# Two-layer attention and mixture-of-experts forward pass over 4096 tokens

A Trainium2 kernel in raw Bass, and a series of changes to it. Each change is traced through the code, then its result is given.

Each engine runs its own program, ordered against the others by semaphores, over 8 chunks of 512 tokens. Stage 0 projects q, k and v; each attention layer then runs 16 rounds, one per batch and group of four heads, with PE scores, ACT exponentials and PE value products accumulated in bank[0]. The first attention layer is causal and clips its exponentials, while the second is full and subtracts row maxima. After each attention layer an end stage normalises the residual, picks the top two experts in sc8, runs the experts through hid and normalises again. SP moves q and k through DRAM scratch and stores the output, Pool stages v and computes rstd, and Chain.link makes an engine wait for its own last instruction.

## The inputs

The reference program's inputs, by name, type and shape:

~~~text
L0_attn_x: float32 [4, 1024, 128]
L0_attn_Wqkv: float32 [384, 128]
L0_attn_Wout: float32 [128, 128]
L0_ffn_Wg: float32 [8, 128]
L0_ffn_W1: float32 [8, 256, 128]
L0_ffn_W2: float32 [8, 256, 128]
L0_ffn_W3: float32 [8, 128, 256]
L1_attn_w_qkv: float32 [384, 128]
L1_attn_w_out: float32 [128, 128]
L1_attn_b_out: float32 [128]
L1_ffn_rW1: float32 [128, 256]
L1_ffn_rb1: float32 [256]
L1_ffn_rW2: float32 [256, 4]
L1_ffn_rb2: float32 [4]
L1_ffn_We1: float32 [4, 128, 512]
L1_ffn_be1: float32 [4, 512]
L1_ffn_We2: float32 [4, 512, 128]
L1_ffn_be2: float32 [4, 128]
~~~

## The kernel

This version passes the check below. Parts that the changes do not touch are left out, as marked.

~~~python
from contextlib import ExitStack
import numpy as np
import concourse.bass as bass
from concourse import mybir
ALU = mybir.AluOpType
ACT = mybir.ActivationFunctionType
AXX = mybir.AxisListType.X
F32 = mybir.dt.float32
F32R = mybir.dt.float32r
U32 = mybir.dt.uint32
P = 128
B, T, D, H = 4, 1024, 128, 16
DK = D // H
NTOK = B * T
CH = 512
TPC = CH // P
CPB = T // CH
KT = T // P
NT = NTOK // P
HG = 4
G = H // HG
NG = B * G
SLOT = 32
E0, F0 = 8, 256
E1, F1 = 4, 512
NH = E0 * F0 // P
assert NH == E1 * F1 // P
SCALE = float(DK) ** -0.5
CLIP = 10.0
EPS = 1e-5
NS = 2
def steps_of(causal):
    out = []
    for qc in range(CPB):
        for kt in range(KT if not causal else (qc + 1) * TPC):
            for hp in range(HG // 2):
                q0 = max(qc * CH, kt * P) if causal else qc * CH
                out.append([qc, kt, hp, q0, (qc + 1) * CH - q0, False])
        out[-1][5] = True
    return out
# ... lines 41 to 72 left out
    def spare_base(self, i):
        return self.jobs0 + len(self.turn) + self.jobs * (i - 1)
    def max_jobs_at(self, s):
        if self.causal or s < 4:
            return range(0)
        return range(min(3 * (s - 4), self.max_jobs), min(3 * (s - 3), self.max_jobs))
class Chain:
    def __init__(self, eng, sem):
        self.eng, self.sem, self.base, self.n = eng, sem, 0, 0
    def at(self, base):
        self.base, self.n = base, 0
    def link(self, ins, apart=None):
        self.n += 1
        ins.then_inc(self.sem, 1)
        self.eng.wait_ge(self.sem, self.base + self.n)
        if apart is not None:
            self.eng.sem_inc(apart, 1)
def build_program(nc, d, out):
    with ExitStack() as ctx:
        def sb(name, shape, dt=F32):
            return ctx.enter_context(nc.sbuf_tensor(name, shape, dt))
        def sem(name):
            return ctx.enter_context(nc.semaphore(name))
        bank = [ctx.enter_context(nc.psum_tensor(f"bank{i}", [P, CH], F32)) for i in range(4)]
        score = [ctx.enter_context(nc.psum_tensor(f"score{i}", [P, 2, CH], F32)) for i in range(NS)]
# ... lines 98 to 159 left out
        q_scr = [nc.dram_tensor(f"q_scr{n}", [B, 4, P, T], F32, kind="Internal").ap() for n in range(2)]
        k_scr = [nc.dram_tensor(f"k_scr{n}", [B, 4, P, T], F32, kind="Internal").ap() for n in range(2)]
# ... lines 162 to 214 left out
        CONSTS = [(ident, "ident"), (den_pick, "den_pick"), (tri, "tri"), (expert_row, "expert_row"),
                  (iota8, "iota8"), (w_qkv0, "w_qkv0"), (w_o[0], "w_o0"), (w_o[1], "w_o1")]
        WEIGHTS = [(w_qkv1, "w_qkv1"), (rope_a, "rope_a"), (rope_b, "rope_b"), (wg, "wg"), (w1, "w1"),
                   (w2, "w2"), (w3, "w3"), (rw1, "rw1"), (rb1, "rb1"), (rw2, "rw2"), (we1, "we1"),
                   (be1, "be1"), (we2, "we2"), (be2, "be2")]
        ALL_CONSTS = 16 * (len(CONSTS) + 1)
        ALL_W = 16 * (len(WEIGHTS) + 2)
        x_tiles = d["x"].rearrange("(t p) c -> p t c", p=P)
        out_tiles = out.rearrange("(t p) c -> p t c", p=P)
        def bg(i):
            return i // G, i % G
        def pe_max_job(pe, L, i, p, m):
            qt, j, half = m // (HG * 2), m // 2 % HG, m % 2
            pe.wait_ge(L.smax_free, i * L.max_jobs + m + 1)
            r = slice(SLOT * j, SLOT * j + 3 * DK)
            nc.tensor.matmul(bank[1 + m % 2][:, :], q_st[p][r, qt * P:(qt + 1) * P],
                             k_st[p][r, half * CH:(half + 1) * CH],
                             start=True, stop=True).then_inc(L.smax_ready, 1)
        def pe_turn(pe, L, i, half, job):
            if half == 0:
                pe.wait_ge(L.negmax_ready, i + 1)
            pe.wait_ge(L.spare_free, job + 1)
            for t in range(TPC):
                last = nc.tensor.transpose(bank[3][0:2 * HG, t * P:(t + 1) * P],
                                           negmax2[:, half * TPC + t, :], ident[:, :])
            last.then_inc(L.spare_ready, 1)
        def pe_norm(pe, L, chunk, job):
            pe.wait_ge(L.o_saved, chunk + 1)
            pe.wait_ge(L.spare_free, job + 1)
            nc.tensor.matmul(bank[3][:, :], den_pick[:, :], o_sb[:, :], start=True,
                             stop=True).then_inc(L.spare_ready, 1)
        def pe_proj(pe, L, chunk, job, g):
            pe.wait_ge(L.on_ready, chunk + 1)
            pe.wait_ge(L.spare_free, job + 1)
            for t in range(TPC):
                last = nc.tensor.matmul(bank[3][:, t * P:(t + 1) * P], o_n[:, t * P:(t + 1) * P],
                                        w_o[L.n][:, g, :], start=True, stop=True)
            last.then_inc(L.spare_ready, 1)
        def pe_scores(pe, L, i, p, s):
            qc, kt, hp, q0, w, _ = L.steps[s]
            pe.wait_ge(L.exp_done, i * L.S + s + 1)
            for a in range(2):
                j = 2 * hp + a
                r = slice(SLOT * j, SLOT * j + L.k_rows)
                last = nc.tensor.matmul(score[s % NS][:, a, 0:w], k_st[p][r, kt * P:(kt + 1) * P],
                                        q_st[p][r, q0:q0 + w], start=True, stop=True)
            last.then_inc(L.scores_ready, 1)
        def pe_round(pe, L, i, p, prev, nxt):
            b, g = bg(i)
            if L.causal:
                pe.wait_ge(L.stacks_loaded[p], 16 * 2 * HG * (i // 2 + 1))
            else:
                pe.wait_ge(L.aug_loaded[p], 16 * 2 * (i // 2 + 1))
            pe.wait_ge(L.v_staged, i + 1)
            job = 0 if prev else None
            base = L.spare_base(i) if prev else len(L.turn)
            pe_scores(pe, L, i, p, 0)
            for s, (qc, kt, hp, q0, w, last_step) in enumerate(L.steps):
# ... lines 273 to 276 left out
                else:
                    pe.wait_ge(L.exp_done, NS + i * L.S + s + 1)
                if kt == 0 and hp == 0:
                    pe.wait_ge(L.o_free, CPB * i + qc + 1)
                for a in range(2):
                    j = 2 * hp + a
                    last = nc.tensor.matmul(bank[0][SLOT * j:SLOT * (j + 1), q0 - qc * CH:q0 - qc * CH + w],
                                            v_st[p][:, kt, j, :], probs[s % NS][:, a, 0:w],
                                            start=(kt == 0), stop=(s + 2 > L.last[qc]))
                last.then_inc(L.pv_done, 1)
                if nxt:
                    if s == 4 and not L.causal:
                        pe.wait_ge(L.stacks_loaded[1 - p], 16 * 2 * HG * ((i + 1) // 2 + 1))
                    for m in L.max_jobs_at(s):
                        pe_max_job(pe, L, i + 1, 1 - p, m)
# ... lines 292 to 303 left out
        def pe_attention(pe, L):
            pe.wait_ge(L.stacks_loaded[0], 16 * 2 * HG)
            if not L.causal:
                for m in range(L.max_jobs):
# ... lines 308 to 318 left out
        def act_exp(act, L, i, s):
            w = L.steps[s][4]
            act.wait_ge(L.scores_ready, i * L.S + s + 1)
            act.wait_ge(L.pv_done, i * L.S + s + 1)
            nc.scalar.activation(probs[s % NS][:, :, 0:w], score[s % NS][:, :, 0:w], ACT.Exp,
                                 scale=SCALE).then_inc(L.exp_done, 1)
        def act_turn(act, L, half, job):
            act.wait_ge(L.spare_ready, job + 1)
            nc.scalar.activation(negmax_t[:, half * CH:(half + 1) * CH], bank[3][0:2 * HG, :],
                                 ACT.Copy).then_inc(L.spare_free, 1)
        def act_round(act, L, i, p, prev, nxt):
            base = (L.spare_base(i) + 4) if prev else len(L.turn) + 2
            act_exp(act, L, i, 0)
            for s in range(L.S):
                if s + 1 < L.S:
                    act_exp(act, L, i, s + 1)
                if nxt and s in L.turn:
                    h = L.turn.index(s)
                    if h == 0:
                        act.wait_ge(L.aug_loaded[p], 32 * (i // 2 + 1))
                    act_turn(act, L, h, base + h)
        def act_attention(act, L):
            if not L.causal:
                act_turn(act, L, 0, 0)
                act_turn(act, L, 1, 1)
            act_round(act, L, 0, 0, False, True)
            with act.Fori(0, NG // 2 - 1) as u:
                act_round(act, L, 2 * u + 1, 1, True, True)
                act_round(act, L, 2 * u + 2, 0, True, True)
            act_round(act, L, NG - 1, 1, True, False)
        def dve_clip(dve, L, i, s):
            qc, kt, hp, q0, w, _ = L.steps[s]
            dve.wait_ge(L.exp_done, NS + i * L.S + s + 1)
            e = probs[s % NS]
            diagonal = q0 == kt * P
            ins = nc.vector.tensor_scalar(e[:, :, 0:w], e[:, :, 0:w], float(np.exp(-CLIP)),
                                          float(np.exp(CLIP)), ALU.max, ALU.min)
            if diagonal:
                dve_chain[0].link(ins)
                ins = nc.vector.tensor_tensor(e[:, :, 0:P], e[:, :, 0:P],
                                              tri[:, None, :].broadcast_to([P, 2, P]), ALU.mult)
            ins.then_inc(L.clip_done, 1)
        def dve_save_o(dve, L, i, qc):
            dve.wait_ge(L.pv_done, NS + i * L.S + L.last[qc] + 1)
            ins = nc.vector.tensor_copy(o_sb[:, :], bank[0][:, :])
            ins.then_inc(L.o_free, 1)
        dve_chain = [None]
        def dve_norm(dve, L, chunk, job):
            dve.wait_ge(L.spare_ready, job + 1)
            dve_chain[0].link(nc.vector.reciprocal(o_rcp[:, :], bank[3][:, :]))
            dve.sem_inc(L.spare_free, 1)
            dve.wait_ge(L.o_saved, chunk + 1)
            nc.vector.tensor_tensor(o_n[:, :], o_sb[:, :], o_rcp[:, :], ALU.mult).then_inc(L.on_ready, 1)
        def dve_proj(dve, L, job, tile):
            dve.wait_ge(L.spare_ready, job + 1)
            xv = x_tm[:, bass.ds(tile, TPC), :]
            nc.vector.tensor_tensor(xv, xv, bank[3][:, :].rearrange("p (t c) -> p t c", c=D),
                                    ALU.add).then_inc(L.spare_free, 1)
        def dve_max_job(dve, L, i, m):
            qt, j, half = m // (HG * 2), m // 2 % HG, m % 2
            dve.wait_ge(L.smax_ready, i * L.max_jobs + m + 1)
            nc.vector.tensor_reduce(negmax_h[:, qt, j, half:half + 1], bank[1 + m % 2][:, :], AXX, ALU.max,
                                    negate=True).then_inc(L.smax_free, 1)
        def dve_negmax(dve, L, i):
            dve.wait_ge(L.smax_free, NS + (i + 1) * L.max_jobs)
            c = dve_chain[0]
            c.link(nc.vector.tensor_tensor(negmax[:, :, :], negmax_h[:, :, :, 0], negmax_h[:, :, :, 1], ALU.min))
            c.link(nc.vector.tensor_copy(negmax2[:, :, 0:HG].bitcast(F32R), negmax[:, :, :]))
            nc.vector.tensor_tensor(negmax2[:, :, HG:2 * HG].bitcast(F32R), negmax[:, :, :],
                                    negmax2[:, :, 0:HG], ALU.subtract).then_inc(L.negmax_ready, 1)
        def links(L, prev, nxt):
            n = (1 if prev else 0) + 1 + (2 if nxt and not L.causal else 0)
            return n + (sum(x[3] == x[1] * P for x in L.steps) if L.causal else 0)
        def dve_round(dve, L, i, prev, nxt):
# ... lines 393 to 397 left out
            for s, (qc, kt, hp, q0, w, last_step) in enumerate(L.steps):
                if L.causal and s + 1 < L.S:
                    dve_clip(dve, L, i, s + 1)
                if last_step:
                    dve.wait_ge(L.pv_done, NS + i * L.S + s + 1)
                    if qc == 1 or prev:
                        dve.wait_ge(L.on_ready, CPB * i + qc)
                    nc.vector.tensor_copy(o_sb[:, :], bank[0][:, :]).then_inc(L.o_saved, 1)
                    dve.wait_ge(L.o_saved, CPB * i + qc + 1)
                    dve.sem_inc(L.o_free, 1)
                if nxt:
# ... lines 409 to 420 left out
        def dve_attention(dve, L):
            c = dve_chain[0] = Chain(dve, L.chain)
            total = 0
            if not L.causal:
                for m in range(L.max_jobs):
                    dve_max_job(dve, L, 0, m)
                dve_negmax(dve, L, 0)
                total = 2
            c.at(total)
            dve_round(dve, L, 0, False, True)
            total += links(L, False, True)
            assert c.base + c.n == total
            per = links(L, True, True)
            with dve.Fori(0, NG // 2 - 1) as u:
                for k in range(2):
                    c.at(total + (2 * u + k) * per)
                    dve_round(dve, L, 2 * u + 1 + k, True, True)
                    assert c.n == per
            total += (NG - 2) * per
            c.at(total)
            dve_round(dve, L, NG - 1, True, False)
            end = L.spare_base(NG - 1) + 4
            dve_norm(dve, L, CPB * NG - 1, end)
            dve_proj(dve, L, end + 1, (B - 1) * KT + TPC)
        def pool_stage_v(pool, L, i, p):
            b, g = bg(i)
            pool.wait_ge(L.pv_done, NS + i * L.S - L.S if isinstance(i, int) else NS + (i - 1) * L.S)
            nc.gpsimd.tensor_copy(v_st[p][:, :, :, 0:DK],
                                  v_all[:, bass.ds(b * KT, KT), bass.ds(g * HG * DK, HG * DK)].rearrange(
                                      "p t (j c) -> p t j c", c=DK)).then_inc(L.v_staged, 1)
        def sp_load_stacks(sp, L, i, p):
            b, g = bg(i)
            for scr, st, terms in ((k_scr, k_st, 4), (q_scr, q_st, 4 if L.causal else 3)):
                for j in range(HG):
                    src = scr[L.n][bass.ds(b, 1), 0:terms, bass.ds(g * HG * DK + j * DK, DK), :]
                    sp.dma_start(st[p][SLOT * j:SLOT * j + terms * DK, :].bitcast(F32),
                                 src.rearrange("b t c n -> (b t) c n")).then_inc(L.stacks_loaded[p], 16)
        def sp_load_aug(sp, L, i, p):
            sp.wait_ge(L.spare_free, 1 + (len(L.turn) if isinstance(i, int) and i == 0
                                          else L.spare_base(i)))
            for k in range(2):
                r = 3 * DK + k
                sp.dma_start(q_st[p][r:r + SLOT * (HG - 1) + 1:SLOT, :].bitcast(F32),
                             negmax_t[k * HG:(k + 1) * HG, :].bitcast(F32)).then_inc(L.aug_loaded[p], 16)
        def sp_attention(sp, L):
            sp_load_stacks(sp, L, 0, 0)
# ... lines 467 to 471 left out
            with sp.Fori(0, NG // 2 - 1) as u:
                for k in range(2):
                    i = 2 * u + 2 + k
                    sp.wait_ge(L.pv_done, NS + (i - 1) * L.S)
                    sp_load_stacks(sp, L, i, k)
                    if not L.causal:
                        sp_load_aug(sp, L, i, k)
        def pool_attention(pool, L):
            for i in range(2):
                nc.gpsimd.tensor_copy(v_st[i][:, :, :, 0:DK],
                                      v_all[:, 0:KT, i * HG * DK:(i + 1) * HG * DK].rearrange(
                                          "p t (j c) -> p t j c", c=DK)).then_inc(L.v_staged, 1)
            with pool.Fori(0, NG // 2 - 1) as u:
                for k in range(2):
                    i = 2 * u + 2 + k
                    pool.wait_ge(L.pv_done, NS + (i - 1) * L.S)
                    b, g = bg(i)
                    nc.gpsimd.tensor_copy(v_st[k][:, :, :, 0:DK],
                                          v_all[:, bass.ds(b * KT, KT), bass.ds(g * HG * DK, HG * DK)].rearrange(
                                              "p t (j c) -> p t j c", c=DK)).then_inc(L.v_staged, 1)
        def pe_turn_tiles(dst, src):
            for t in range(TPC):
                last = nc.tensor.transpose(dst[:, t * P:(t + 1) * P], src[:, t, :], ident[:, :])
            return last
        def pe_qkv(pe, st, c, w, x, rope):
            n = 4 if rope else 2
            for a in range(n):
                last = nc.tensor.matmul(hbank[a], w[:, a, :], x[:, :], start=True, stop=True)
            for t in range(TPC):
                last = nc.tensor.matmul(bank[0][:, t * P:(t + 1) * P], x[:, t * P:(t + 1) * P], w[:, n, :],
                                        start=True, stop=True)
            last.then_inc(st.qkv_ready, 1)
        def sp_store_halves(sp, st, n, c, b, hh):
            sp.wait_ge(st.halves_lo, 2 * (c + 1))
            sp.wait_ge(st.halves_hi, 2 * (c + 1))
            for a, scr, order in ((0, q_scr, "hhll" if n == 0 else "hhl"), (1, k_scr, "hlhl" if n == 0 else "hlh")):
                for t, what in enumerate(order):
                    src = qk_hi[a] if what == "h" else qk_lo[a]
                    dst = scr[n][bass.ds(b, 1), t, :, hh * CH:(hh + 1) * CH].rearrange("b c n -> (b c) n")
                    sp.dma_start(dst, src[:, :].bitcast(F32)).then_inc(st.stored, 16)
        STORES = [8 * 16, 6 * 16]
        def dve_layernorm(dve, c_, x, o, pool_wait, pool_sig, val):
            for t in range(TPC):
                ins = nc.vector.bn_stats(st6[:, t, :], x[:, t, :])
            c_.link(ins, apart)
            for t in range(TPC):
                ins = nc.vector.bn_aggr(mv[:, t, :], st6[:, t, :])
            ins.then_inc(pool_wait, 1)
            dve.wait_ge(pool_wait, val)
            dve.wait_ge(pool_sig, val)
            for t in range(TPC):
                ins = nc.vector.tensor_scalar(o[:, t, :], x[:, t, :], mv[:, t, 0:1], rstd[:, t:t + 1],
                                              ALU.subtract, ALU.mult)
            return ins
        def pool_rstd(pool, pc, wait, sig, val):
            pool.wait_ge(wait, val)
            pool.sem_inc(apart_pool, 1)
            pc.link(nc.gpsimd.tensor_scalar(rstd[:, :], mv[:, :, 1], EPS, None, ALU.add))
            nc.gpsimd.tensor_tensor(rstd[:, :], rstd[:, :], mhalf[:, :], ALU.pow).then_inc(sig, 1)
        HPC = NH
        def pe_ffn_h(pe, st, c, n, layer):
            pe.wait_ge(st.s_done, c * HPC + n + 1)
            if layer == 0:
                pe.wait_ge(st.u_done, c * HPC + n + 1)
                e, f = n // 2, n % 2
                nc.tensor.matmul(hbank[n % 2], w1[:, e, f * P:(f + 1) * P], xt[0][:, :], start=True, stop=True)
# ... lines 538 to 544 left out
        def pe_ffn(pe, st, c, layer):
            w = w3 if layer == 0 else we2
            pe_ffn_h(pe, st, c, 0, layer)
            for n in range(HPC):
                if n + 1 < HPC:
                    pe_ffn_h(pe, st, c, n + 1, layer)
                pe.wait_ge(st.hid_ready, c * HPC + n + 1)
                nc.tensor.matmul(bank[0][:, :], w[:, n, :], hid[n % 2][:, :], start=(n == 0),
                                 stop=(layer == 0 and n == HPC - 1)).then_inc(st.y_done, 1)
            if layer == 1:
                nc.tensor.matmul(bank[0][:, :], be2[:, :], gate_t[0:E1, :], start=False,
                                 stop=True).then_inc(st.y_done, 1)
        YPC = [HPC, HPC + 1]
        def experts(layer):
            return E0 if layer == 0 else E1
        def pe_end_stage(pe, st, c, layer, hh):
            pe.wait_ge(st.norm, c + 1)
            pe.wait_ge(st.done, c + 1)
            pe_turn_tiles(bank[3], xs[0]).then_inc(st.x_turned, 1)
            pe.wait_ge(st.xt_ready, c + 1)
            if layer == 0:
# ... lines 566 to 599 left out
        def act_end_stage(act, st, c, layer, hh):
            act.wait_ge(st.x_turned, c + 1)
            nc.scalar.activation(xt[0][:, :], bank[3][:, :], ACT.Copy).then_inc(st.xt_ready, 1)
            if layer == 1:
                act.wait_ge(st.h_ready, c * (HPC + 1) + 1)
                for f in range(2):
                    last = nc.scalar.activation(rh[:, f, :], hbank[f], ACT.Gelu, bias=rb1[:, f:f + 1])
# ... lines 607 to 610 left out
            else:
                nc.scalar.activation(e_sm[:, :, :], sc8[:, :, 0:E1], ACT.Exp).then_inc(st.gate_exp, 1)
            act.wait_ge(st.gates_turned, c + 1)
            nc.scalar.activation(gate_t[:, :], bank[2][0:8, :], ACT.Copy).then_inc(st.gate_t, 1)
            n_e = experts(layer)
            for e in range(n_e):
                act.wait_ge(st.gbc_ready, c * n_e + e + 1)
                nc.scalar.activation(gate_bc[:, e, :], bank[1 + e % 2][:, :], ACT.Copy).then_inc(st.gbc_saved, 1)
            for n in range(HPC):
                act.wait_ge(st.h_ready, (c * HPC + n + 1) if layer == 0 else (c * (HPC + 1) + n + 2))
                if n >= 2:
                    act.wait_ge(st.hid_ready, c * HPC + n - 1)
                if layer == 0:
                    nc.scalar.activation(act_s[n % 2][:, :], hbank[n % 2], ACT.Silu).then_inc(st.s_done, 1)
                else:
                    nc.scalar.activation(act_s[n % 2][:, :], hbank[n % 2], ACT.Gelu,
                                         bias=be1[:, n:n + 1]).then_inc(st.s_done, 1)
            act.wait_ge(st.y_done, (c + 1) * YPC[layer])
            nc.scalar.activation(y_sb[:, :], bank[0][:, :], ACT.Copy).then_inc(st.y_saved, 1)
            if layer == 0:
                act.wait_ge(st.xt2_turned, c + 1)
                nc.scalar.activation(xt[1][:, :], bank[3][:, :], ACT.Copy).then_inc(st.xt2_ready, 1)
                for a in range(2):
                    act.wait_ge(st.rot_sum, 2 * c + a + 1)
                    nc.scalar.activation(qk_hi[a][:, :], rot[2 * a][:, :], ACT.Copy).then_inc(st.halves_hi, 1)
        LINKS = [12, 14]
        def dve_gates(dve, ch, st, c, layer):
            dve.wait_ge(st.router_in, c + 1)
            if layer == 0:
                ch.link(nc.vector.tensor_copy(sc8[:, :, :], bank[1][:, 0:TPC * 8].rearrange("p (t e) -> p t e", e=8)), apart)
            else:
                lg = bank[1][:, 0:TPC * E1].rearrange("p (t e) -> p t e", e=E1)
                ch.link(nc.vector.tensor_tensor(sc8[:, :, 0:E1], lg, rb2[:, None, :].broadcast_to([P, TPC, E1]), ALU.add))
                ch.link(nc.vector.tensor_reduce(lead[:, :], sc8[:, :, 0:E1], AXX, ALU.max))
                nc.vector.tensor_tensor(sc8[:, :, 0:E1], sc8[:, :, 0:E1],
                                        lead[:, :, None].broadcast_to([P, TPC, E1]),
                                        ALU.subtract).then_inc(st.gate_pre, 1)
                dve.wait_ge(st.gate_exp, c + 1)
                ch.link(nc.vector.tensor_reduce(lead[:, :], e_sm[:, :, :], AXX, ALU.add))
                ch.link(nc.vector.reciprocal(lead[:, :], lead[:, :]))
                ch.link(nc.vector.tensor_tensor(sc8[:, :, 0:E1], e_sm[:, :, :],
                                                lead[:, :, None].broadcast_to([P, TPC, E1]), ALU.mult), apart)
            for t in range(TPC):
                ins = nc.vector.max(mx8[:, t, :], sc8[:, t, :])
            ch.link(ins, apart)
            for t in range(TPC):
                ins = nc.vector.max_index(ix8[:, t, :], mx8[:, t, :], sc8[:, t, :])
            ch.link(ins)
            ch.link(nc.vector.tensor_copy(ixf[:, :, :], ix8[:, :, :]))
            if layer == 0:
                nc.vector.tensor_tensor(lead[:, :], mx8[:, :, 1], mx8[:, :, 0], ALU.subtract).then_inc(st.gate_pre, 1)
                dve.wait_ge(st.gate_exp, c + 1)
                ch.link(nc.vector.tensor_scalar(p12[:, 0, :], p12[:, 1, :], 1.0, None, ALU.add))
                ch.link(nc.vector.reciprocal(p12[:, 0, :], p12[:, 0, :]))
                ch.link(nc.vector.tensor_tensor(p12[:, 1, :], p12[:, 1, :], p12[:, 0, :], ALU.mult))
            else:
                ch.link(nc.vector.tensor_copy(p12[:, :, :], mx8[:, :, 0:2].rearrange("p t k -> p k t")))
            for t in range(TPC):
                for k in range(2):
                    ins = nc.vector.tensor_scalar(gts[:, k, t, :], iota8[:, :], ixf[:, t, k:k + 1],
                                                  p12[:, k, t:t + 1], ALU.is_equal, ALU.mult)
            ch.link(ins)
            nc.vector.tensor_tensor(gts[:, 0, :, :], gts[:, 0, :, :], gts[:, 1, :, :], ALU.add).then_inc(st.gates, 1)
        def dve_rope_halves(dve, st, c, hh):
            dve.wait_ge(st.qkv_ready, c + 1)
            for a in range(2):
                nc.vector.tensor_tensor(rot[2 * a][:, :], hbank[2 * a], rope_a[:, hh * CH:(hh + 1) * CH], ALU.mult)
                nc.vector.tensor_tensor(rot[2 * a + 1][:, :], hbank[2 * a + 1], rope_b[:, hh * CH:(hh + 1) * CH],
                                        ALU.mult).then_inc(st.rot_done, 1)
        def dve_end_stage(dve, st, c, layer, hh, tile):
            ch = dve_chain[0]
            dve.wait_ge(st.done, c + 1)
            xv = x_tm[:, bass.ds(tile, TPC), :]
            dve.sem_inc(apart, 1)
            if layer == 1:
                ch.link(nc.vector.tensor_tensor(res[:, :, :], xv, b_o1[:, None, :].broadcast_to([P, TPC, D]), ALU.add))
            else:
                ch.link(nc.vector.tensor_copy(res[:, :, :], xv))
            dve_layernorm(dve, ch, res, xs[0], st.stats, st.rstd, c + 1).then_inc(st.norm, 1)
            dve_gates(dve, ch, st, c, layer)
            n_e = experts(layer)
            dve.wait_ge(st.gbc_saved, NS + (c + 1) * n_e)
            for n in range(HPC):
                e = n * n_e // HPC
                dve.wait_ge(st.s_done, NS + c * HPC + n + 1)
                if n >= 2:
                    dve.wait_ge(st.y_done, c * YPC[layer] + n - 1)
                if layer == 0:
                    nc.vector.tensor_tensor(lin_u[n % 2][:, :], hbank[2 + n % 2], gate_bc[:, e, :],
                                            ALU.mult).then_inc(st.u_done, 1)
                    dve.wait_ge(st.u_done, NS + c * HPC + n + 1)
                    nc.vector.tensor_tensor(hid[n % 2][:, :], act_s[n % 2][:, :], lin_u[n % 2][:, :],
                                            ALU.mult).then_inc(st.hid_ready, 1)
                else:
                    nc.vector.tensor_tensor(hid[n % 2][:, :], act_s[n % 2][:, :], gate_bc[:, e, :],
                                            ALU.mult).then_inc(st.hid_ready, 1)
            dve.wait_ge(st.y_turned, c + 1)
            ch.link(nc.vector.tensor_tensor(res[:, :, :], xs[0][:, :, :],
                                            bank[3][:, :].rearrange("p (t c) -> p t c", c=D), ALU.add))
            dve_layernorm(dve, ch, res, xs[1], st.stats2, st.rstd2, c + 1).then_inc(st.norm2, 1)
            if layer == 0:
                dve.wait_ge(st.norm2, c + 1)
                dve.sem_inc(apart, 1)
                nc.vector.tensor_copy(xv, xs[1][:, :, :]).then_inc(st.x_kept, 1)
                dve_rope_halves(dve, st, c, hh)
                nc.vector.tensor_copy(v_all[:, bass.ds(tile, TPC), :],
                                      bank[0][:, :].rearrange("p (t c) -> p t c", c=D)).then_inc(st.v_saved, 1)
                for a in range(2):
                    dve.wait_ge(st.halves_hi, 2 * c + a + 1)
                    nc.vector.tensor_tensor(qk_lo[a][:, :], rot[2 * a][:, :], qk_hi[a][:, :].bitcast(F32),
                                            ALU.subtract).then_inc(st.halves_lo, 1)
        def pool_end_stage(pool, pc, st, c, layer):
            pool_rstd(pool, pc, st.stats, st.rstd, c + 1)
            pool_rstd(pool, pc, st.stats2, st.rstd2, c + 1)
            if layer == 0:
                for a in range(2):
                    pool.wait_ge(st.rot_done, 2 * c + a + 1)
                    nc.gpsimd.tensor_tensor(rot[2 * a][:, :], rot[2 * a][:, :], rot[2 * a + 1][:, :],
                                            ALU.add).then_inc(st.rot_sum, 1)
        @block.sync
        def _(sp):
            for t, name in CONSTS:
                sp.dma_start(t[tuple(slice(None) for _ in t.shape)], d[name]).then_inc(const_loaded, 16)
            sp.dma_start(x_tm[:, :, :], x_tiles).then_inc(const_loaded, 16)
            for t, name in WEIGHTS:
                sp.dma_start(t[tuple(slice(None) for _ in t.shape)], d[name]).then_inc(w_loaded, 16)
            sp.dma_start(b_o1[:, :], d["b_o1"].broadcast_to([P, D])).then_inc(w_loaded, 16)
            sp.dma_start(rb2[:, :], d["rb2"].broadcast_to([P, E1])).then_inc(w_loaded, 16)
            sp.wait_ge(fills, 4)
            for b in range(B):
                for hh in range(2):
                    sp.dma_start(k_scr[1][b, 3, :, hh * CH:(hh + 1) * CH],
                                 gate_bc[:, 0, :]).then_inc(ones_stored, 16)
            sp.wait_ge(ones_stored, 16 * 2 * B)
            st = stages[0]
            with sp.Fori(0, B) as b:
                for hh in range(2):
                    c = 2 * b + hh
                    sp.wait_ge(st.x_turned, c + 1)
                    sp.dma_start(xs[0][:, :, :], x_tiles[:, bass.ds(c * TPC, TPC), :]).then_inc(st.x_in, 16)
                    sp_store_halves(sp, st, 0, c, b, hh)
            sp.wait_ge(st.stored, STORES[0] * 2 * B)
            sp_attention(sp, layers[0])
            st = stages[1]
            with sp.Fori(0, B) as b:
                for hh in range(2):
                    c = 2 * b + hh
                    sp_store_halves(sp, st, 1, c, b, hh)
                    sp.wait_ge(st.stored, STORES[1] * (c + 1))
                    sp.wait_ge(st.v_saved, c + 1)
                    sp.wait_ge(st.x_kept, c + 1)
                    sp.sem_inc(st.done, 1)
            sp_attention(sp, layers[1])
            st = stages[2]
            with sp.Fori(0, 2 * B) as c:
                sp.wait_ge(st.norm2, c + 1)
                sp.dma_start(out_tiles[:, bass.ds(c * TPC, TPC), :], xs[1][:, :, :]).then_inc(st.stored, 16)
                sp.wait_ge(st.stored, 16 * (c + 1))
                sp.sem_inc(st.done, 1)
        @block.gpsimd
        def _(pool):
            nc.gpsimd.memset(gate_bc[:, 0, :], 1.0).then_inc(fills, 1)
            for p in range(2):
                nc.gpsimd.memset(v_st[p][:, :, :, :], 1.0).then_inc(fills, 1)
            nc.gpsimd.memset(mhalf[:, :], -0.5).then_inc(fills, 1)
            pool.wait_ge(stages[0].v_saved, 2 * B)
            pool_attention(pool, layers[0])
            pc = Chain(pool, stages[1].pool_chain)
            with pool.Fori(0, 2 * B) as c:
                pc.at(2 * c)
                pool_end_stage(pool, pc, stages[1], c, 0)
            pool.wait_ge(stages[1].v_saved, 2 * B)
            pool.wait_ge(layers[0].pv_done, NS + NG * layers[0].S)
            pool_attention(pool, layers[1])
            pc = Chain(pool, stages[2].pool_chain)
            with pool.Fori(0, 2 * B) as c:
                pc.at(2 * c)
                pool_end_stage(pool, pc, stages[2], c, 1)
        @block.scalar
        def _(act):
            act.wait_ge(const_loaded, ALL_CONSTS)
            st = stages[0]
            with act.Fori(0, 2 * B) as c:
                act.wait_ge(st.x_turned, c + 2)
                nc.scalar.activation(xt[0][:, :], bank[3][:, :], ACT.Copy).then_inc(st.xt_ready, 1)
                act.wait_ge(st.qkv_ready, c + 1)
                act.wait_ge(st.done, c + 1)
                for a in range(2):
                    nc.scalar.activation(qk_hi[a][:, :], hbank[a], ACT.Copy).then_inc(st.halves_hi, 1)
# ... lines 800 to 807 left out
        def _(dve):
            for L in layers:
                dve.sem_inc(L.exp_done, NS)
                dve.sem_inc(L.pv_done, NS)
                dve.sem_inc(L.o_free, 1)
                dve.sem_inc(L.spare_free, 1)
                dve.sem_inc(L.smax_free, NS)
            for st in stages[1:]:
                dve.sem_inc(st.s_done, NS)
                dve.sem_inc(st.gbc_saved, NS)
                dve.sem_inc(st.done, 1)
            dve.sem_inc(stages[1].u_done, NS)
            dve.sem_inc(stages[0].x_turned, 1)
            dve.sem_inc(stages[0].done, 1)
            dve.wait_ge(const_loaded, ALL_CONSTS)
            dve.wait_ge(fills, 4)
            st = stages[0]
            with dve.Fori(0, 2 * B) as c:
                dve.wait_ge(st.qkv_ready, c + 1)
                for a in range(2):
                    dve.wait_ge(st.halves_hi, 2 * c + a + 1)
                    nc.vector.tensor_tensor(qk_lo[a][:, :], hbank[a], qk_hi[a][:, :].bitcast(F32),
                                            ALU.subtract).then_inc(st.halves_lo, 1)
                nc.vector.tensor_copy(v_all[:, bass.ds(c * TPC, TPC), :],
                                      bank[0][:, :].rearrange("p (t c) -> p t c", c=D)).then_inc(st.v_saved, 1)
                dve.wait_ge(st.stored, STORES[0] * (c + 1))
                dve.wait_ge(st.v_saved, c + 1)
                dve.sem_inc(st.done, 1)
            dve_attention(dve, layers[0])
            dve.wait_ge(w_loaded, ALL_W)
            dve.wait_ge(layers[0].spare_free, 1 + layers[0].spare_base(NG - 1) + 6)
            ch = dve_chain[0] = Chain(dve, stages[1].chain)
            with dve.Fori(0, B) as b:
                for hh in range(2):
                    c = 2 * b + hh
                    ch.at(c * LINKS[0])
                    dve_end_stage(dve, stages[1], c, 0, hh, c * TPC)
                    assert ch.n == LINKS[0], ch.n
            dve_attention(dve, layers[1])
            dve.wait_ge(layers[1].spare_free, 1 + layers[1].spare_base(NG - 1) + 6)
            ch = dve_chain[0] = Chain(dve, stages[2].chain)
            ch.link(nc.vector.memset(sc8[:, :, E1:8], -1.0))
            with dve.Fori(0, 2 * B) as c:
                ch.at(1 + c * LINKS[1])
                dve_end_stage(dve, stages[2], c, 1, 0, c * TPC)
                assert ch.n == LINKS[1], ch.n
        @block.tensor
        def _(pe):
            pe.wait_ge(const_loaded, ALL_CONSTS)
            pe.wait_ge(fills, 4)
            st = stages[0]
            with pe.Fori(0, 2 * B) as c:
                pe.wait_ge(st.x_in, 16 * (c + 1))
                pe_turn_tiles(bank[3], xs[0]).then_inc(st.x_turned, 1)
                pe.wait_ge(st.xt_ready, c + 1)
                pe.wait_ge(st.done, c + 1)
                pe_qkv(pe, st, c, w_qkv0, xt[0], False)
            pe.wait_ge(st.v_saved, 2 * B)
            pe_attention(pe, layers[0])
            pe.wait_ge(w_loaded, ALL_W)
            with pe.Fori(0, 2 * B) as c:
                pe_end_stage(pe, stages[1], c, 0, 0)
            pe.wait_ge(stages[1].done, 2 * B + 1)
            pe_attention(pe, layers[1])
            with pe.Fori(0, 2 * B) as c:
                pe_end_stage(pe, stages[2], c, 1, 0)
_IN_NAMES = ["x", "ident", "den_pick", "tri", "expert_row", "iota8", "w_qkv0", "w_qkv1", "w_o0", "w_o1", "rope_a",
             "rope_b", "b_o1", "wg", "w1", "w2", "w3", "rw1", "rb1", "rw2", "rb2", "we1", "be1", "we2", "be2"]
def _layout(i):
# ... lines 877 to 889 left out
    o["iota8"] = np.tile(np.arange(E0, dtype=f), (P, 1))
# ... lines 891 to 899 left out
    o["rope_a"] = c(np.tile(np.concatenate([cos, sin]), (H, 1)))
    o["rope_b"] = c(np.tile(np.concatenate([-sin, cos]), (H, 1)))
# ... lines 902 to 919 left out
def kernel(**inputs):
    import concourse.bacc as _bacc
    from concourse.bass_utils import run_bass_kernel_spmd as _run
    nc = _bacc.Bacc("TRN2", target_bir_lowering=False, num_devices=1)
    arrays = {f"in_{k}": v for k, v in _layout(inputs).items()}
    aps = {k: nc.dram_tensor(f"in_{k}", arrays[f"in_{k}"].shape, F32, kind="ExternalInput").ap() for k in _IN_NAMES}
    out = nc.dram_tensor("out_dram", (NTOK, D), F32, kind="ExternalOutput").ap()
    build_program(nc, aps, out)
    r = _run(nc, [arrays], core_ids=[0])
    return np.asarray(r.results[0]["out_dram"]).reshape(B, T, D)
~~~

## The check

Each version is built for the chip and then run in the instruction-level simulator with its race detector on. The run must end, and the outputs must be finite and agree with the reference within bounds. A version can fail by a data race (a PSUM bank conflict among them), a semaphore race, a deadlock, NaN or inf, wrong values, a read of memory that it has not written, or a refusal by the build. The simulator fills memory that was never written with NaN and refuses most reads of bytes that still belong to an earlier tile.

## Change 1, to the kernel above

~~~diff
--- before.py
+++ after.py
@@ -358,10 +358,6 @@
                 ins = nc.vector.tensor_tensor(e[:, :, 0:P], e[:, :, 0:P],
                                               tri[:, None, :].broadcast_to([P, 2, P]), ALU.mult)
             ins.then_inc(L.clip_done, 1)
-        def dve_save_o(dve, L, i, qc):
-            dve.wait_ge(L.pv_done, NS + i * L.S + L.last[qc] + 1)
-            ins = nc.vector.tensor_copy(o_sb[:, :], bank[0][:, :])
-            ins.then_inc(L.o_free, 1)
         dve_chain = [None]
         def dve_norm(dve, L, chunk, job):
             dve.wait_ge(L.spare_ready, job + 1)
@@ -442,12 +438,6 @@
             end = L.spare_base(NG - 1) + 4
             dve_norm(dve, L, CPB * NG - 1, end)
             dve_proj(dve, L, end + 1, (B - 1) * KT + TPC)
-        def pool_stage_v(pool, L, i, p):
-            b, g = bg(i)
-            pool.wait_ge(L.pv_done, NS + i * L.S - L.S if isinstance(i, int) else NS + (i - 1) * L.S)
-            nc.gpsimd.tensor_copy(v_st[p][:, :, :, 0:DK],
-                                  v_all[:, bass.ds(b * KT, KT), bass.ds(g * HG * DK, HG * DK)].rearrange(
-                                      "p t (j c) -> p t j c", c=DK)).then_inc(L.v_staged, 1)
         def sp_load_stacks(sp, L, i, p):
             b, g = bg(i)
             for scr, st, terms in ((k_scr, k_st, 4), (q_scr, q_st, 4 if L.causal else 3)):
@@ -773,6 +763,8 @@
             for p in range(2):
                 nc.gpsimd.memset(v_st[p][:, :, :, :], 1.0).then_inc(fills, 1)
             nc.gpsimd.memset(mhalf[:, :], -0.5).then_inc(fills, 1)
+            nc.gpsimd.memset(sc8[:, :, :], -1.0).then_inc(fills, 1)
+            pool.wait_ge(fills, 5)
             pool.wait_ge(stages[0].v_saved, 2 * B)
             pool_attention(pool, layers[0])
             pc = Chain(pool, stages[1].pool_chain)
~~~

The change deletes the functions dve_save_o and pool_stage_v, and it adds a Pool memset of sc8 to -1.0 that increments fills, followed by a Pool wait for fills to reach 5. Two things are to be checked: whether the memset of sc8 is ordered before the first DVE write of sc8 in dve_gates, and whether each wait for fills at 4 still covers the four earlier memsets.

Pool issues five memsets, on gate_bc[:, 0, :], v_st[0], v_st[1], mhalf and sc8, each adding 1 to fills, and then `pool.wait_ge(fills, 5)`. Further on in the same Pool program, pool_rstd raises st.rstd with its ALU.pow instruction. In dve_end_stage the DVE runs dve_layernorm, whose `dve.wait_ge(pool_sig, val)` needs that increment, and only then dve_gates. The first copy into `sc8[:, :, :]` therefore follows the finished memset.

`sp.wait_ge(fills, 4)` and the DVE and PE waits at 4 now look at a semaphore that ends at 5. The Trainium skill (GPSIMD Engine Reference) states that a core starts an instruction after finishing its share of the one before, and that an instruction completes when all eight cores are done. The sc8 memset is issued last, so it cannot be counted ahead of the other four, and a count of 4 means exactly those four.

Layer 1 still refills its spare columns through `ch.link(nc.vector.memset(sc8[:, :, E1:8], -1.0))`.

Verdict: it passes the check.

Result: the version passed the check.

## Change 2, to the kernel above

~~~diff
--- before.py
+++ after.py
@@ -773,6 +773,8 @@
             for p in range(2):
                 nc.gpsimd.memset(v_st[p][:, :, :, :], 1.0).then_inc(fills, 1)
             nc.gpsimd.memset(mhalf[:, :], -0.5).then_inc(fills, 1)
+            nc.gpsimd.memset(sc8[:, :, :], -1.0).then_inc(fills, 1)
+            pool.wait_ge(fills, 5)
             pool.wait_ge(stages[0].v_saved, 2 * B)
             pool_attention(pool, layers[0])
             pc = Chain(pool, stages[1].pool_chain)
@@ -846,9 +848,8 @@
             dve_attention(dve, layers[1])
             dve.wait_ge(layers[1].spare_free, 1 + layers[1].spare_base(NG - 1) + 6)
             ch = dve_chain[0] = Chain(dve, stages[2].chain)
-            ch.link(nc.vector.memset(sc8[:, :, E1:8], -1.0))
             with dve.Fori(0, 2 * B) as c:
-                ch.at(1 + c * LINKS[1])
+                ch.at(c * LINKS[1])
                 dve_end_stage(dve, stages[2], c, 1, 0, c * TPC)
                 assert ch.n == LINKS[1], ch.n
         @block.tensor
~~~

The change replaces the DVE memset of sc8[:, :, E1:8] before the last stage with a Pool memset of all of sc8 at the start, and drops the 1 from the chain base. Two things are to be checked: whether sc8[:, :, E1:8] holds -1.0 when nc.vector.max reads it in layer 1, and whether every threshold on stages[2].chain equals the increments made by then.

Pool writes -1.0 into all of sc8 once, before any end stage. The DVE then runs stage 1 for 8 chunks, and the layer 0 branch of dve_gates copies `bank[1][:, 0:TPC * 8]` into `sc8[:, :, :]`, all eight columns. In stage 2 the layer 1 branch writes only `sc8[:, :, 0:E1]`, columns 0 to 3. Columns 4 to 7 therefore hold the raw router outputs of the last layer 0 chunk when `nc.vector.max(mx8[:, t, :], sc8[:, t, :])` reads eight columns.

Each layer 1 chunk makes 1 link for res, 1 and 1 in the two layer norms, 10 in dve_gates and 1 for the second res, which is LINKS[1] = 14. With no link before the loop, `ch.at(c * LINKS[1])` matches the increments, so the chain holds.

The softmax values sum to 1, so the second is at most 0.5. Wherever a stale output exceeds it, that output enters mx8, max_index returns a column from 4 up, and an expert of layer 1 loses its gate. The outputs are wrong.

Verdict: it gives wrong values.

Result: the version gave wrong values.

~~~text
output 0 (4, 1024, 128): relative error 3.588e-01 (under 2e-2 is asked for); farthest at (0, 509, 26): 2.9842398166656494 for -0.4013945460319519
~~~

## Change 3, to the kernel above

~~~diff
--- before.py
+++ after.py
@@ -679,9 +679,7 @@
                                         ALU.mult).then_inc(st.rot_done, 1)
         def dve_end_stage(dve, st, c, layer, hh, tile):
             ch = dve_chain[0]
-            dve.wait_ge(st.done, c + 1)
             xv = x_tm[:, bass.ds(tile, TPC), :]
-            dve.sem_inc(apart, 1)
             if layer == 1:
                 ch.link(nc.vector.tensor_tensor(res[:, :, :], xv, b_o1[:, None, :].broadcast_to([P, TPC, D]), ALU.add))
             else:
@@ -773,6 +771,8 @@
             for p in range(2):
                 nc.gpsimd.memset(v_st[p][:, :, :, :], 1.0).then_inc(fills, 1)
             nc.gpsimd.memset(mhalf[:, :], -0.5).then_inc(fills, 1)
+            nc.gpsimd.memset(sc8[:, :, :], -1.0).then_inc(fills, 1)
+            pool.wait_ge(fills, 5)
             pool.wait_ge(stages[0].v_saved, 2 * B)
             pool_attention(pool, layers[0])
             pc = Chain(pool, stages[1].pool_chain)
@@ -820,7 +820,7 @@
             dve.sem_inc(stages[0].x_turned, 1)
             dve.sem_inc(stages[0].done, 1)
             dve.wait_ge(const_loaded, ALL_CONSTS)
-            dve.wait_ge(fills, 4)
+            dve.wait_ge(fills, 5)
             st = stages[0]
             with dve.Fori(0, 2 * B) as c:
                 dve.wait_ge(st.qkv_ready, c + 1)
~~~

The change removes the st.done wait and the first apart increment from dve_end_stage, adds a Pool memset of sc8 counted on fills, and raises the DVE's fills wait to 5. Two things are to be checked: whether DVE writes to xs[1] and qk_lo still follow the SP stores of the previous chunk, and whether res is rewritten only after its earlier readers are done.

In the end stages st.done starts at 1 and SP adds 1 after the stores of each chunk have landed. PE still has `pe.wait_ge(st.done, c + 1)` before the transposes that raise st.x_turned; ACT waits for st.x_turned before its st.s_done increments; and the DVE waits for `NS + c * HPC + n + 1` on st.s_done before it writes xs[1] or qk_lo. The previous chunk's stores are thus finished, and this place holds.

The second dve_layernorm of a chunk reads res in four tensor_scalar instructions, issued after the waits on st.stats2 and st.rstd2. The last of them raises st.norm2. In layer 0 the DVE then executes `dve.wait_ge(st.norm2, c + 1)`, but layer 1 skips that block. The next trip of `with dve.Fori(0, 2 * B) as c:` opens with the link whose tensor_tensor writes res.

The deleted st.done wait was what tied that write to st.norm2, through SP's `sp.wait_ge(st.norm2, c + 1)`. Now the DVE's last waits cover bn_aggr and Pool's rstd, but none of the four reads. Queue order signals no completion, so the write to res races with them.

Verdict: it fails with a data race.

Result: the version failed with a data race.

~~~text
RaceCondition: Single-core race (core 0)
WRITE(res) without proper synchronization with prior op READ(res) which is DVE instruction #2769, but this WRITE is only synchronized with DVE instructions through #2768.
Prior Instruction I-4554 : DVE TensorScalarPtr wait:S[st2_rstd2]>=R[DVE_tmp_4353] out=[dt.float32@xs1_set:[[512, 128], [1, 128]]] in=[dt.float32@res_set:[[512, 128], [1, 128]], dt.float32@mv_set:[[8, 128], [1, 1]], dt.float32@rstd_set:[[4, 128], [1, 1]]] op0=AluOpType.subtract reverse0=False op1=AluOpType.mult reverse1=False apply_transpose=False is_tensor_scalar_addr=False is_scalar_tensor_tensor=False is_tensor_tensor_scan=False negate_second_output=False 
[cut]
~~~

## Change 4, on top of change 1

~~~diff
--- before.py
+++ after.py
@@ -763,8 +763,6 @@
             for p in range(2):
                 nc.gpsimd.memset(v_st[p][:, :, :, :], 1.0).then_inc(fills, 1)
             nc.gpsimd.memset(mhalf[:, :], -0.5).then_inc(fills, 1)
-            nc.gpsimd.memset(sc8[:, :, :], -1.0).then_inc(fills, 1)
-            pool.wait_ge(fills, 5)
             pool.wait_ge(stages[0].v_saved, 2 * B)
             pool_attention(pool, layers[0])
             pc = Chain(pool, stages[1].pool_chain)
~~~

The change removes the Pool memset of sc8 to -1.0, with its increment of fills, and the Pool wait for fills to reach 5. Two things are to be checked: whether every column of sc8 that nc.vector.max reads in either layer is written with the intended value beforehand, and whether every remaining wait on fills asks for a count that the remaining memsets reach.

In layer 0, dve_gates copies `bank[1][:, 0:TPC * 8]` into `sc8[:, :, :]`, so all eight columns are written, and link waits for the copy before `nc.vector.max`. In layer 1, `ch.link(nc.vector.memset(sc8[:, :, E1:8], -1.0))` runs after stage 1's last copy and is waited for before the loop. The loop writes only `sc8[:, :, 0:E1]`, so columns 4 to 7 stay at -1.0, below every softmax value. Each column that max reads is set on the DVE, without Pool's help.

Four memsets remain on fills: gate_bc[:, 0, :], v_st[0], v_st[1] and mhalf. SP, DVE and PE each wait for 4, which those four reach; the wait for 5 leaves together with its fifth increment.

Pool's own later use of these buffers is ordered through the DVE. The DVE passes `dve.wait_ge(fills, 4)` before it raises stages[0].v_saved and, later, st.stats. Pool waits for v_saved before it overwrites v_st, and for st.stats before it reads mhalf.

Verdict: it passes the check.

Result: the version passed the check.
